# A change to a kernel

A Trainium2 kernel in raw Bass. Each change is traced through the code before it is run; then its result is given, and at the end why.

## The inputs

From the reference program:

~~~python
kernel_name = 'mk_conv_seq_d2_conv_nchw64_r2_2a6a9c'
~~~

The reference program's inputs, by name, type and shape:

~~~text
x: float32 [8, 32, 128, 128]
L0_conv_conv_w: float32 [72, 32]
L0_conv_bn_gamma: float32 [72]
L0_conv_bn_beta: float32 [72]
L0_conv_bn_mean: float32 [72]
L0_conv_bn_var: float32 [72]
L0_conv_lamb_l: float32 [32]
L0_conv_lamb_h: float32 [32]
L0_conv_inside_all: float32 [32, 1, 1]
L1_conv_w1: float32 [32, 32, 20, 20]
~~~

## The kernel

This version passes the check below. Parts that the changes do not touch are left out, as marked.

~~~python
from contextlib import ExitStack
import numpy as np
import concourse.bass as bass
from concourse import mybir
N, C, H = 8, 32, 128
MODES = 20
GROUPS, TAPS = 8, 9
J, Q, S = 4, 3, 2
SQ = S * Q
NP = SQ * 2 * J + 2 * J
NU = 2 * MODES + 4
NEDGE = 2 * (S * MODES + 1)
NDATA = SQ * NU + 2 * NEDGE
KT = TAPS + 1
KROWS = KT * J
PLANE = SQ * MODES
ND, NA, NB = 2 * PLANE, 3 * SQ * 8, 4 * PLANE
NTERM = 9
HALF = 33
NW = 2 * HALF
NF = 21 * 2
TRIPLES = 11
# ... lines 23 to 29 stand in the diff
O_BT = O_BAS + 3 * PLANE
O_TW = O_BT + N * N
O_LH = O_TW + NW
NC128 = O_LH + 3 * H
O_TAB = 0
O_MA = ND + NA + NB
O_MB, O_MC = O_MA + H, O_MA + 2 * H
O_PICK = O_MA + 3 * H
NC40 = O_PICK + GROUPS * TAPS
P_L, P_H, P_IN = 0, C, 2 * C
P_GAMMA = 3 * C
P_BETA, P_MEAN, P_VAR = P_GAMMA + GROUPS, P_GAMMA + 2 * GROUPS, P_GAMMA + 3 * GROUPS
NPAR = P_GAMMA + 4 * GROUPS
def frequency(s, j, q):
    a = min(Q * j + q, MODES // 2)
# ... lines 45 to 47 left out
def gaussian():
    k = np.exp(-0.5 * np.arange(-REACH, REACH + 1, dtype=np.float32) ** 2)
    return (k / k.sum()).astype(np.float64)
def blur_matrix(n):
    k = gaussian()
    m = np.zeros((n, n))
    for o in range(n):
        for i in range(2 * REACH + 1):
            m[o, min(max(o + i - REACH, 0), n - 1)] += k[i]
    return m
def constants():
# ... lines 59 to 87 left out
    for j in range(J):
        for s in range(S):
            for q in range(Q):
                a = frequency(s, j, q)
                ea = np.exp(1j * th * a)
                for b in range(MODES):
# ... lines 94 to 105 left out
                    if a == 0 and bb == 0:
                        d[TAPS, j, 0, s, q, b] = 1
                for di in (-1, 0, 1):
                    for dj in (-1, 1):
                        t, r = (di + 1) * 3 + dj + 1, (0 if dj < 0 else 1)
                        parts = [(r, ea ** di), (2 + r, -1j * ea ** di)]
                        if di:
                            parts.append((4 + (0 if di < 0 else 2) + r, 1 if di < 0 else ea))
                        for k, z in parts:
                            m = ([z, -1j * z * np.conj(ea), -z * np.conj(ea)] if dj < 0
                                 else [-1j * np.conj(ea) * z, z, 1j * z])
                            f[t, j, :, s, q, k] = np.real(m)
    table = np.concatenate([d.reshape(KROWS, ND), f.reshape(KROWS, NA), e.reshape(KROWS, NB)], 1)
    kept = np.concatenate([np.arange(HALF), np.arange(H - HALF, H)])
    tw = np.zeros((2, 2, BPAD, H))
    for b in range(MODES):
# ... lines 122 to 128 stand in the diff
        for a in range(MODES + 1):
            lh[s, s * NF + 2 * a] = rows @ np.cos(th * h * a)
            lh[s, s * NF + 2 * a + 1] = rows @ np.sin(th * h * a)
    wide = np.zeros((128, NC128), np.float32)
    pair = np.zeros((2, H // 2, 2, 2, NP))
    for i in range(2):
        pair[i, :, :, i] = lt.reshape(H // 2, 2, NP)
    wide[:, O_LT:O_RU] = pair.reshape(H, 4 * NP)
    wide[:, O_RU:O_RE] = ru.reshape(H, -1)
    wide[:, O_RE:O_BAS] = re
    wide[:, O_BAS:O_BT] = basis.reshape(1, -1)
    wide[:, O_BT:O_TW] = blur_matrix(N).T.reshape(1, -1)
    wide[:, O_TW:O_LH] = tw
    wide[:, O_LH:] = lh.transpose(1, 0, 2).reshape(128, -1)
# ... lines 143 to 145 left out
    narrow[:, O_MA:O_MB] = own * (t < TAPS)[:, None]
    narrow[:, O_MB:O_MC] = own * (t == TAPS // 2)[:, None]
    narrow[:, O_MC:O_PICK] = -1.0 * own * (t == TAPS)[:, None]
    narrow[:, O_PICK:] = np.tile(t[:, None] == np.arange(TAPS)[None], (1, GROUPS))
    return wide, narrow
def hartley_conv_kernel(nc, x, wide, narrow, params, conv_wt, mix_w, out):
# ... lines 152 to 154 left out
    AX = mybir.AxisListType
    HC = C // 2
    G1 = 8
    NG1 = C // G1
    def view(ap, *dims):
        return bass.AP(tensor=ap.tensor, offset=ap.offset, ap=[ap.ap[0], *[list(d) for d in dims]])
    def from_(n, least):
        return not isinstance(n, int) or n >= least
    ctx = ExitStack()
    with ctx:
        def sb(name, shape):
            return ctx.enter_context(nc.sbuf_tensor(name, shape, fp32))
# ... lines 167 to 181 stand in the diff
        gain = sb("gain", [KROWS, 3, C])
        pick = sb("pick", [KROWS, GROUPS, TAPS])
        kb_mul = sb("kb_mul", [KROWS, 128])
        kb_add = sb("kb_add", [KROWS, 128])
        kb_tmp = sb("kb_tmp", [KROWS, 128])
        kb = sb("kb", [KROWS, 128])
        lf_all = sb("lf_all", [KROWS, GROUPS * TAPS])
        lf = sb("lf", [KROWS, GROUPS])
        lf_bn = sb("lf_bn", [KROWS, GROUPS])
        lf_tanh = sb("lf_tanh", [KROWS, GROUPS])
# ... lines 192 to 203 stand in the diff
        ps = ctx.enter_context(nc.psum_tensor("ps", [128, 8, 512], fp32))
# ... lines 205 to 276 stand in the diff
                    pe.wait_ge(coef_used, m)
# ... lines 278 to 299 stand in the diff
                pe.wait_ge(pool_done, n + 1)
                if from_(n, 1):
                    pe.wait_ge(k_step, (n - 1) * K_LINKS + 1)
# ... lines 303 to 327 stand in the diff
                    for s in range(S):
                        last = nc.tensor.matmul(
                            view(ps[q * C:(q + 1) * C, b // 8, at:at + 1], (1, 2 * J * N)),
                            w_sb[:, (s * Q + q) * MODES + b, :],
                            mixin[:, q * MODES + b, :, 1 - s:3 - s, :], start=(s == 0), stop=(s == 1))
                if b % 8 == 7 or b == MODES - 1:
                    last.then_inc(mix_done, 1)
            def to_columns(n, u):
                pe.wait_ge(modes_act, n + 1)
                pe.wait_ge(modes_dve, n + 1)
                if from_(n, 1):
                    pe.wait_ge(cols_act, n)
                    pe.wait_ge(cols_dve, n)
                for t in range(TRIPLES):
                    last = nc.tensor.matmul(ps[0:3 * NF, B_T + t // 6, (t % 6) * NW:(t % 6 + 1) * NW],
                                            modes[:, u, 3 * t:3 * t + 3, :], const(O_TW, (1, NW)),
                                            start=True, stop=True)
                    if t in (5, TRIPLES - 1):
                        last.then_inc(t_done, 1)
            def to_rows(n, u):
                pe.wait_ge(cols_act, n + 1)
# ... lines 349 to 360 stand in the diff
                to_rows(n - 1, (n - 1) % 2)
            with pe.Fori(1, 3) as it:
                for u in (1, 0):
                    n = it * 2 + (2 - u)
                    to_columns(n, u)
                    to_rows(n - 1, 1 - u)
            to_columns(N - 1, 1)
# ... lines 368 to 377 stand in the diff
                cs, v = quad // 2, quad % 2
                part = slice(32 * quad, 32 * quad + 32)
                for q in range(Q):
                    rows_q = slice(q * C, q * C + C)
                    for s in range(S):
                        js = [j for j in range(J) if (Q * j + q <= MODES // 2 if s == 0
                                                      else 0 < Q * j + q < MODES // 2)]
                        c = Q * js[0] + q
                        at = 2 * ((c if s == 0 else MODES - c) + v) + cs
                        step = 2 * Q if s == 0 else -2 * Q
                        last = copy(view(modes[part, u, 0, at:at + 1], (step, len(js)), (NF, C)),
                                    slot_view(n, rows_q, s * J + js[0], len(js)))
            last.then_inc(sem_done, 1)
        def place_rows(copy, k, u):
            s, t, nt = CHUNKS[k]
            return copy(view(rows[:, u, 3 * t + s, 0:1], (3 * H, nt), (H - HALF, 2), (1, HALF)),
                        view(ps[:, B_F[k % 3], 0:1], (NW, nt), (HALF, 2), (1, HALF)))
        def unmix(copy, bank):
            b0, nb = bank * 8, min(8, MODES - bank * 8)
            copy(view(mixed[:, 0, 0, b0:b0 + 1], (BPAD, J), (S * J * BPAD, N), (1, nb)),
                 view(ps[0:Q * C, bank, 0:1], (2 * N, J), (1, N), (2 * J * N, nb)))
            skip = 0
            if bank == 0:
                skip = 1
                copy(view(mixed[:, 0, J, 0:1], (BPAD, J), (S * J * BPAD, N)),
                     view(ps[0:Q * C, 0, N:N + 1], (2 * N, J), (1, N)))
# ... lines 404 to 443 stand in the diff
            unmix(nc.scalar.copy, 2).then_inc(mixed_act, 1)
            def modes_step(n, u):
                if from_(n, 2):
                    act.wait_ge(t_done, n * 2 - 2)
                place_modes(nc.scalar.copy, (0, 1), n, u, modes_act)
# ... lines 449 to 481 stand in the diff
            nc.vector.tensor_scalar(bn[:, 1, :], par_g[3], 1e-5, None, ALU.add).then_inc(setup, 1)
            nc.vector.scalar_tensor_tensor(gain[:, 0, :], par[:, P_IN:P_IN + C], 1.0, par[:, P_L:P_L + C],
                                           op0=ALU.add, op1=ALU.mult)
            tt(gain[:, 1, :], par[:, P_IN:P_IN + C], par[:, P_L:P_L + C], ALU.mult)
            nc.vector.tensor_scalar(gain[:, 2, :], par[:, P_H:P_H + C], 1.0, None, ALU.add).then_inc(setup, 1)
            dve.wait_ge(root_done, 1)
            nc.vector.reciprocal(lf[:, :], bn[:, 0, :]).then_inc(setup, 1)
            dve.wait_ge(setup, 3)
            def gains(i):
                return view(gain[:, i, 0:1], (0, J), (1, C))
            tt(bn[:, 0, :], par_g[0], lf[:, :], ALU.mult).then_inc(setup, 1)
            tt(view(kb_mul[:, 0:1], (C, J), (1, C)), gains(0),
               view(k_narrow[:, O_MA:O_MA + 1], (C, J), (1, C)), ALU.mult)
            tt(view(kb_add[:, 0:1], (C, J), (1, C)), gains(1),
               view(k_narrow[:, O_MC:O_MC + 1], (C, J), (1, C)), ALU.mult)
            tt(view(kb_tmp[:, 0:1], (C, J), (1, C)), gains(2),
               view(k_narrow[:, O_MB:O_MB + 1], (C, J), (1, C)), ALU.mult).then_inc(setup, 1)
# ... lines 499 to 502 left out
            tt(lf_bn[:, :], par_g[2], bn[:, 0, :], ALU.mult).then_inc(setup, 1)
            dve.wait_ge(setup, 6)
            tt(bn[:, 1, :], par_g[1], lf_bn[:, :], ALU.subtract).then_inc(setup, 1)
            dve.wait_ge(setup, 7)
            def taps(n):
                base = n * K_LINKS
                dve.wait_ge(lf_done, n + 1)
                tt(lf_all[:, :], ps[0:KROWS, B_LF, 0:GROUPS * TAPS],
                   view(pick[:, 0, 0:1], (1, GROUPS * TAPS)), ALU.mult).then_inc(k_step, 1)
                dve.wait_ge(k_step, base + 1)
                tr(lf[:, :], view(lf_all[:, 0:1], (TAPS, GROUPS), (1, TAPS)), AX.X, ALU.add).then_inc(k_step, 1)
                dve.wait_ge(k_step, base + 2)
                tt(lf_bn[:, :], lf[:, :], bn[:, 1, :], ALU.add).then_inc(bn_done, 1)
                dve.wait_ge(tanh_done, n + 1)
                tt(view(kb_tmp[:, 0:1], (C, J), (J, GROUPS), (1, C // GROUPS)),
                   view(lf_tanh[:, 0:1], (0, J), (1, GROUPS), (0, C // GROUPS)),
                   view(kb_mul[:, 0:1], (C, J), (J, GROUPS), (1, C // GROUPS)), ALU.mult).then_inc(k_step, 1)
                dve.wait_ge(k_step, base + 3)
                tt(kb[:, :], kb_tmp[:, :], kb_add[:, :], ALU.add).then_inc(kb_done, 1)
            def combine(m, u):
                base = m * F_LINKS
                entry = lambda at, *dims: view(data[:, u, at:at + 1], *dims)
                low = lambda at, *dims: view(ps[:, B_COEF, at:at + 1], *dims)
                edge = SQ * NU
                dve.wait_ge(coef_done, m + 1)
                dve.wait_ge(data_out, m + 1)
                tt(view(prod_a[:, 0, 0:1], (8 * SQ, 3), (8, SQ), (1, 4)), entry(2 * MODES, (0, 3), (NU, SQ), (1, 4)),
                   low(ND, (8 * SQ, 3), (8, SQ), (1, 4)), ALU.mult)
                tt(view(prod_a[:, 0, 4:5], (8, 3 * SQ), (1, 4)),
                   entry(edge + NEDGE // 2 - 1, (0, 3 * SQ), (NEDGE // 2, 4)),
                   low(ND + 4, (8, 3 * SQ), (1, 4)), ALU.mult).then_inc(f_step, 1)
                tt(view(terms[:, 0, 0:1], (MODES, SQ), (PLANE, 2), (1, MODES)),
                   entry(0, (NU, SQ), (MODES, 2), (1, MODES)),
                   low(0, (MODES, SQ), (PLANE, 2), (1, MODES)), ALU.mult)
                for s in range(S):
                    at = s * Q * MODES
                    last = tt(view(terms[:, 2, at:at + 1], (PLANE, 4), (MODES, Q), (1, MODES)),
                              entry(edge + s * MODES, (NEDGE // 2, 4), (0, Q), (1, MODES)),
                              view(ps[:, B_COEF + 1, at:at + 1], (PLANE, 4), (MODES, Q), (1, MODES)), ALU.mult)
                last.then_inc(coef_used, 1)
                dve.wait_ge(f_step, base + 1)
                tr(coef_a[:, :], prod_a[:, :, :], AX.X, ALU.add).then_inc(f_step, 1)
                dve.wait_ge(f_step, base + 2)
# ... lines 546 to 593 stand in the diff
                place_modes(nc.vector.tensor_copy, (2, 3), n, u, modes_dve)
            def cols_step(n, u):
# ... lines 596 to 624 stand in the diff
            nc.gpsimd.memset(mixin[:, :, :, :, :], 0.0)
            nc.gpsimd.memset(mixed[:, :, :, :], 0.0).then_inc(zeroed, 1)
            nc.gpsimd.memset(modes[:, :, :, :], 0.0)
# ... lines 628 to 640 stand in the diff
                pool.wait_ge(acc_done, n)
# ... lines 642 to 667 stand in the diff
    wide, narrow = constants()
    w1 = np.asarray(inputs["L1_conv_w1"])
    a_at = np.array([[[frequency(s, j, q) for q in range(Q)] for s in range(S)] for j in range(J)])
    b_at = np.array([[column(s, b) for b in range(MODES)] for s in range(S)])
    mix_w = w1[:, :, a_at[:, :, :, None], b_at[None, :, None, :]]
    mix_w = mix_w.transpose(2, 0, 3, 4, 5, 1).reshape(J * C, S * Q * MODES, C)
    edges = [0] * REACH + list(range(C)) + [C - 1] * REACH
    mix_w = np.ascontiguousarray(mix_w[:, :, edges])
    def per_channel(a):
        return np.broadcast_to(np.asarray(a).reshape(1, C), (KROWS, C))
    def per_tap(a):
        a = np.asarray(a).reshape(GROUPS, TAPS).T
# ... lines 680 to 698 left out
~~~

## The check

Each version is built for the chip and then run in the instruction-level simulator with its race detector on. The run must end, and the outputs must be finite and agree with the reference within bounds. A version can fail by a data race, a semaphore race, a deadlock, NaN or inf, wrong values, a read of memory that it has not written, or a refusal by the build. The simulator fills memory that was never written with NaN and refuses most reads of bytes that still belong to an earlier tile.

## Change 1, to the kernel above

~~~diff
--- before.py
+++ after.py
@@ -23,7 +23,8 @@
 BPAD = 32
 REACH = 4
 CPAD = C + 2 * REACH
-WSTEP = S * Q * MODES // N
+WSHARES = N - 2
+WSTEP = S * Q * MODES // WSHARES
 O_LT, O_RU = 0, 4 * NP
 O_RE = O_RU + S * 2 * NU
 O_BAS = O_RE + NEDGE
@@ -122,7 +123,7 @@
         tw[0, 0, b], tw[0, 1, b] = np.cos(th * h * b), -np.sin(th * h * (b + 1))
         tw[1, 0, b], tw[1, 1, b] = -np.sin(th * h * b), -np.cos(th * h * (b + 1))
     rows = blur_matrix(H)
-    tw = (tw.reshape(128, H) @ rows.T)[:, kept] * (0.5 / (H * H))
+    tw = (tw.reshape(128, H) @ rows.T)[:, kept] * (0.5 / (H * H) * gaussian()[-1])
     tw[:, HALF] = 0
     lh = np.zeros((3, 128, H))
     for s in range(3):
@@ -167,15 +168,16 @@
         def sem(name):
             return ctx.enter_context(nc.semaphore(name))
         x_ring = sb("x_ring", [H, 2, C // 2, 2 * H])
+        mixed_t = x_ring[:, 0]
         k_wide = sb("k_wide", [128, NC128])
         k_narrow = sb("k_narrow", [KROWS, NC40])
         par = sb("par", [KROWS, NPAR])
         conv_sb = sb("conv_sb", [C, GROUPS * TAPS])
         w_raw = sb("w_raw", [128, S * Q * MODES, CPAD])
         w_acc = sb("w_acc", [128, WSTEP * C])
-        w_pair = sb("w_pair", [128, 2, REACH, WSTEP, C])
+        w_pair = sb("w_pair", [128, REACH, WSTEP, C])
         w_sb = sb("w_sb", [128, S * Q * MODES, C])
-        y_sb = sb("y_sb", [H, NP, C])
+        y_sb = sb("y_sb", [H, 2, NP, C])
         data = sb("data", [128, 2, NDATA])
         pooled = sb("pooled", [C, 1])
         bn = sb("bn", [KROWS, 2, GROUPS])
@@ -192,12 +194,13 @@
         prod_a = sb("prod_a", [128, 3 * SQ, 8])
         coef_a = sb("coef_a", [128, 3 * SQ])
         terms = sb("terms", [128, NTERM, PLANE])
-        xht = sb("xht", [128, 2, PLANE])
+        xht = sb("xht", [128, PLANE])
+        parts = sb("parts", [128, 2, 2, Q * MODES])
         spread = sb("spread", [128, N, PLANE])
         acc = sb("acc", [128, N, PLANE])
+        idle = sb("idle", [128, 512])
         mixin = sb("mixin", [128, Q * MODES, J, 3, N])
         mixed = sb("mixed", [Q * C, N, S * J, BPAD])
-        mixed_t = sb("mixed_t", [Q * C, N, S * J, C])
         modes = sb("modes", [128, 2, C + 1, NF])
         cols = sb("cols", [3 * NF, 2, TRIPLES, NW])
         rows = sb("rows", [H, 2, C, H])
@@ -205,72 +208,90 @@
         consts_in, params_in, narrow_in, rest_in, weights_in = map(
             sem, ("consts_in", "params_in", "narrow_in", "rest_in", "weights_in"))
         x_in = [sem(f"x_in{i}") for i in range(4)]
-        s1_done, y_out, s2_done, pool_done, data_out = map(
-            sem, ("s1_done", "y_out", "s2_done", "pool_done", "data_out"))
+        x_first, idle_ready = sem("x_first"), sem("idle_ready")
+        s1_done, y_out, s2_first, s2_done, pool_done, data_out = map(
+            sem, ("s1_done", "y_out", "s2_first", "s2_done", "pool_done", "data_out"))
         setup, root_done, lf_done, k_step, bn_done, tanh_done, kb_done = map(
             sem, ("setup", "root_done", "lf_done", "k_step", "bn_done", "tanh_done", "kb_done"))
-        coef_done, coef_used, f_step, xht_done, spread_done, acc_done = map(
-            sem, ("coef_done", "coef_used", "f_step", "xht_done", "spread_done", "acc_done"))
-        pairs_done, blur_step, w_done, odd_done = map(sem, ("pairs_done", "blur_step", "w_done", "odd_done"))
-        zeroed, eo_dve, eo_pool, eo_act, mix_done, mixed_act, mixed_dve = map(
-            sem, ("zeroed", "eo_dve", "eo_pool", "eo_act", "mix_done", "mixed_act", "mixed_dve"))
+        coef_done, coef_used, f_step, parts_done, spread_done, acc_done, last_share = map(
+            sem, ("coef_done", "coef_used", "f_step", "parts_done", "spread_done", "acc_done", "last_share"))
+        pairs_done, blur_step = map(sem, ("pairs_done", "blur_step"))
+        zeroed, mixin_dve, mixin_act, mix_done, mixed_act, mixed_dve = map(
+            sem, ("zeroed", "mixin_dve", "mixin_act", "mix_done", "mixed_act", "mixed_dve"))
         turned, modes_act, modes_dve, t_done, cols_act, cols_dve = map(
             sem, ("turned", "modes_act", "modes_dve", "t_done", "cols_act", "cols_dve"))
         f_done, rows_act, rows_dve = map(sem, ("f_done", "rows_act", "rows_dve"))
         out_done = [sem(f"out_done{i}") for i in range(2)]
         B_DATA, B_LF, B_COEF = 4, 5, 6
         B_T, B_F = 3, (5, 6, 7)
-        K_LINKS, F_LINKS = 3, 3
+        K_LINKS, F_LINKS = 3, 5
         wide_row = k_wide[:, 0:1]
         def const(offset, *dims, rows_=128):
             return view(k_wide[0:rows_, offset:offset + 1], *dims)
         block = ctx.enter_context(nc.Block())
-        CHUNKS = [(s, t, (6 if t == 0 else (5 if s < 2 else 4))) for s in range(3) for t in (0, 6)]
+        CHUNKS = [(s, t, (6 if t == 0 else (5 if s < 2 else 4))) for t in (0, 6) for s in range(3)]
+        FIRST = 18
+        PLACED = (1, 3, 3, 4, 5, 5)
+        ROUND = 5
+        def data_at(sq):
+            if sq == 0:
+                return ps[:, B_LF, GROUPS * TAPS:GROUPS * TAPS + NU]
+            return ps[:, B_DATA, sq * NU:(sq + 1) * NU]
         @block.sync
         def _(sp):
             pairs = x.rearrange("n (k s) (p r) w -> n (s p) k (r w)", s=2, r=2)
-            def load(n, u):
-                for half in range(2):
-                    if from_(n, 2):
-                        sp.wait_ge(s1_done, (n - 2) * NG1 + (half + 1) * NG1 // 2)
-                    sp.dma_start(x_ring[:, u, half * HC // 2:(half + 1) * HC // 2, :],
-                                 pairs[n, :, half * HC // 2:(half + 1) * HC // 2, :]
-                                 ).then_inc(x_in[2 * u + half], 16)
+            def load(n, u, half):
+                if from_(n, 2):
+                    sp.wait_ge(s1_done, (n - 2) * NG1 + (half + 1) * NG1 // 2)
+                sp.dma_start(x_ring[:, u, half * HC // 2:(half + 1) * HC // 2, :],
+                             pairs[n, :, half * HC // 2:(half + 1) * HC // 2, :]).then_inc(x_in[2 * u + half], 16)
             sp.dma_start(k_wide[:, 0:O_BAS], wide[:, 0:O_BAS]).then_inc(consts_in, 16)
-            load(0, 0)
+            sp.dma_start(x_ring[:, 0, 0:HC // 4, :], pairs[0, :, 0:HC // 4, :]).then_inc(x_first, 16)
+            sp.dma_start(x_ring[:, 0, HC // 4:HC // 2, :], pairs[0, :, HC // 4:HC // 2, :]).then_inc(x_in[0], 16)
+            load(0, 0, 1)
+            load(1, 1, 0)
             sp.dma_start(par[:, :], params).then_inc(params_in, 16)
             sp.dma_start(conv_sb[:, :], conv_wt).then_inc(params_in, 16)
             sp.dma_start(k_narrow[:, :], narrow).then_inc(narrow_in, 16)
+            load(1, 1, 1)
             sp.dma_start(k_wide[:, O_BAS:], wide[:, O_BAS:]).then_inc(rest_in, 16)
-            load(1, 1)
+            load(2, 0, 0)
             sp.dma_start(w_raw[:, :, :], mix_w).then_inc(weights_in, 16)
-            for n in range(2, N):
-                load(n, n % 2)
+            load(2, 0, 1)
+            for n in range(3, N):
+                for half in range(2):
+                    load(n, n % 2, half)
             def store(n, u):
-                sp.wait_ge(rows_act, n * 3 + 3)
-                sp.wait_ge(rows_dve, n * 3 + 3)
-                dst = out[bass.ds(n, 1), :, :, :] if not isinstance(n, int) else out[n:n + 1, :, :, :]
-                sp.dma_start(dst.rearrange("a c h w -> h (a c) w"), rows[:, u, :, :]).then_inc(out_done[u], 16)
+                for lo, hi, placed in ((0, FIRST, PLACED[1]), (FIRST, C, ROUND)):
+                    sp.wait_ge(rows_act, n * ROUND + placed)
+                    sp.wait_ge(rows_dve, n * ROUND + placed)
+                    dst = out[bass.ds(n, 1), lo:hi, :, :]
+                    sp.dma_start(dst.rearrange("a c h w -> h (a c) w"), rows[:, u, lo:hi, :]
+                                 ).then_inc(out_done[u], 16)
             with sp.Fori(0, N // 2) as it:
                 for u in range(2):
                     store(it * 2 + u, u)
             for u in range(2):
-                sp.wait_ge(out_done[u], 16 * (N // 2))
+                sp.wait_ge(out_done[u], 32 * (N // 2))
         @block.tensor
         def _(pe):
-            def stage1(n, it, u, groups):
-                for g in groups:
-                    if g % 2 == 0:
-                        pe.wait_ge(x_in[2 * u + g // 2], it * 16 + 16)
-                    if from_(n, 1):
-                        pe.wait_ge(y_out, (n - 1) * NG1 + g + 1)
-                    for i in range(G1 // 2):
-                        for r in range(2):
-                            last = nc.tensor.matmul(ps[:, g, 2 * i * NP:2 * (i + 1) * NP],
-                                                    x_ring[:, u, g * G1 // 2 + i, r * H:(r + 1) * H],
-                                                    const(O_LT + r * 2 * NP, (1, 2 * NP)),
-                                                    start=(r == 0), stop=(r == 1))
-                    last.then_inc(s1_done, 1)
+            def keep_busy(count):
+                for _ in range(count):
+                    nc.tensor.matmul(ps[:, 0, :], idle[:, 0:128], idle[:, :], start=True, stop=True)
+            def stage1(n, it, u, g):
+                if isinstance(n, int) and n == 0 and g == 0:
+                    pe.wait_ge(x_first, 16)
+                elif g % 2 == 0 or (isinstance(n, int) and n == 0):
+                    pe.wait_ge(x_in[2 * u + g // 2], it * 16 + 16)
+                if from_(n, 1):
+                    pe.wait_ge(y_out, (n - 1) * NG1 + g + 1)
+                for i in range(G1 // 2):
+                    for r in range(2):
+                        last = nc.tensor.matmul(ps[:, g, 2 * i * NP:2 * (i + 1) * NP],
+                                                x_ring[:, u, g * G1 // 2 + i, r * H:(r + 1) * H],
+                                                const(O_LT + r * 2 * NP, (1, 2 * NP)),
+                                                start=(r == 0), stop=(r == 1))
+                last.then_inc(s1_done, 1)
             def coefficients(m):
                 pe.wait_ge(kb_done, m + 1)
                 if from_(m, 1):
@@ -278,22 +299,27 @@
                 nc.tensor.matmul(ps[:, B_COEF, 0:ND + NA], kb[:, :], k_narrow[:, 0:ND + NA], start=True, stop=True)
                 nc.tensor.matmul(ps[:, B_COEF + 1, 0:NB], kb[:, :], k_narrow[:, ND + NA:O_MA],
                                  start=True, stop=True).then_inc(coef_done, 1)
-            def stage2(n):
-                pe.wait_ge(y_out, (n + 1) * NG1)
-                if from_(n, 1):
-                    pe.wait_ge(data_out, n)
-                for sq in range(SQ):
-                    for cs in range(2):
-                        nc.tensor.matmul(ps[:, B_DATA, sq * NU:(sq + 1) * NU],
-                                         y_sb[:, (sq * 2 + cs) * J:(sq * 2 + cs + 1) * J, :],
-                                         const(O_RU + ((sq // Q) * 2 + cs) * NU, (1, NU)),
-                                         start=(cs == 0), stop=(cs == 1))
-                for r in range(2):
-                    at = SQ * NU + r * NEDGE
-                    last = nc.tensor.matmul(ps[:, B_DATA, at:at + NEDGE],
-                                            y_sb[:, NP - 2 * J + r * J:NP - J + r * J, :],
-                                            const(O_RE, (1, NEDGE)), start=True, stop=True)
-                last.then_inc(s2_done, 1)
+            def stage2(n, u, quarter):
+                if quarter == 0:
+                    pe.wait_ge(y_out, (n + 1) * NG1)
+                    if from_(n, 1):
+                        pe.wait_ge(data_out, n)
+                if quarter < 3:
+                    for sq in (2 * quarter, 2 * quarter + 1):
+                        for cs in range(2):
+                            last = nc.tensor.matmul(data_at(sq),
+                                                    y_sb[:, u, (sq * 2 + cs) * J:(sq * 2 + cs + 1) * J, :],
+                                                    const(O_RU + ((sq // Q) * 2 + cs) * NU, (1, NU)),
+                                                    start=(cs == 0), stop=(cs == 1))
+                        if sq == 0:
+                            last.then_inc(s2_first, 1)
+                else:
+                    for r in range(2):
+                        at = SQ * NU + r * NEDGE
+                        last = nc.tensor.matmul(ps[:, B_DATA, at:at + NEDGE],
+                                                y_sb[:, u, NP - 2 * J + r * J:NP - J + r * J, :],
+                                                const(O_RE, (1, NEDGE)), start=True, stop=True)
+                    last.then_inc(s2_done, 1)
             def filter_logits(n):
                 if not from_(n, 1):
                     pe.wait_ge(params_in, 32)
@@ -303,25 +329,37 @@
                 nc.tensor.matmul(ps[0:KROWS, B_LF, 0:GROUPS * TAPS], view(pooled[:, 0:1], (0, KROWS)),
                                  conv_sb[:, :], start=True, stop=True).then_inc(lf_done, 1)
             def load_step(n, it, u):
-                stage1(n, it, u, (0,))
-                if from_(n, 1):
-                    coefficients(n - 1)
-                stage1(n, it, u, range(1, NG1))
-                stage2(n)
-                filter_logits(n)
+                stage1(n, it, u, 0)
+                stage2(n - 1, 1 - u, 0)
+                stage1(n, it, u, 1)
+                filter_logits(n - 1)
+                stage2(n - 1, 1 - u, 1)
+                stage1(n, it, u, 2)
+                coefficients(n - 1)
+                stage2(n - 1, 1 - u, 2)
+                stage1(n, it, u, 3)
+                stage2(n - 1, 1 - u, 3)
+            pe.wait_ge(idle_ready, 1)
+            keep_busy(4)
             pe.wait_ge(consts_in, 16)
-            for u in range(2):
-                load_step(u, 0, u)
+            for g in range(NG1):
+                stage1(0, 0, 0, g)
+            load_step(1, 0, 1)
             with pe.Fori(1, N // 2) as it:
                 for u in range(2):
                     load_step(it * 2 + u, it, u)
+            stage2(N - 1, 1, 0)
+            filter_logits(N - 1)
+            for quarter in (1, 2, 3):
+                stage2(N - 1, 1, quarter)
             coefficients(N - 1)
-            pe.wait_ge(w_done, N)
+            keep_busy(6)
             pe.wait_ge(rest_in, 16)
-            pe.wait_ge(odd_done, J)
-            pe.wait_ge(eo_dve, J - 1)
-            pe.wait_ge(eo_pool, 1)
-            pe.wait_ge(eo_act, 1)
+            pe.wait_ge(parts_done, N)
+            keep_busy(8)
+            pe.wait_ge(blur_step, WSHARES * REACH)
+            pe.wait_ge(mixin_dve, 1)
+            pe.wait_ge(mixin_act, 1)
             for b in range(MODES):
                 for q in range(Q):
                     at = (b % 8) * 2 * J * N
@@ -349,12 +387,15 @@
                 pe.wait_ge(cols_dve, n + 1)
                 for k, (s, t, nt) in enumerate(CHUNKS):
                     if k >= 3:
-                        pe.wait_ge(rows_dve if k % 2 == 0 else rows_act, n * 3 + (k - 3) // 2 + 1)
+                        pe.wait_ge(rows_dve if k % 2 == 0 else rows_act, n * ROUND + PLACED[k - 3])
                     elif from_(n, 1):
-                        pe.wait_ge(rows_dve if k % 2 == 0 else rows_act, (n - 1) * 3 + (k + 3) // 2 + 1)
+                        pe.wait_ge(rows_dve if k % 2 == 0 else rows_act, (n - 1) * ROUND + PLACED[k + 3])
                     nc.tensor.matmul(ps[:, B_F[k % 3], 0:nt * NW],
                                      const(O_LH + s * H, (1, H), rows_=3 * NF), cols[:, u, t:t + nt, :],
                                      start=True, stop=True).then_inc(f_done, 1)
+            pe.wait_ge(mixed_dve, 1)
+            pe.wait_ge(mixed_act, 1)
+            keep_busy(5)
             to_columns(0, 0)
             for n in (1, 2):
                 to_columns(n, n % 2)
@@ -368,10 +409,7 @@
             to_rows(N - 2, 0)
             to_rows(N - 1, 1)
         def slot_view(n, part, sj, count):
-            if isinstance(n, int):
-                at = mixed_t[part, n, sj, 0:1]
-            else:
-                at = mixed_t[part, bass.ds(n, 1), sj, 0:1]
+            at = mixed_t[part, bass.ds(n, 1), sj * C:sj * C + 1]
             return view(at, (C, count), (1, C))
         def place_modes(copy, quadrants, n, u, sem_done):
             for quad in quadrants:
@@ -404,40 +442,55 @@
             first, at = MODES - b0 - skip, N + skip * 2 * J * N
             return copy(view(mixed[:, 0, J, first:first + 1], (BPAD, J), (S * J * BPAD, N), (-1, nb - skip)),
                         view(ps[0:Q * C, bank, at:at + 1], (2 * N, J), (1, N), (2 * J * N, nb - skip)))
-        def negate_odd(j):
+        def place_parts(copy, j):
             part = slice(C * j, C * j + C)
-            o, neg = (view(mixin[part, 0, j, e, 0:1], (J * 3 * N, Q * MODES), (1, N)) for e in (0, 2))
-            return nc.scalar.mul(neg, o, -1.0)
-        def odd_even(tt, j, e):
+            return copy(view(mixin[part, 0, j, 0, 0:1], (N, 2), (J * 3 * N, Q * MODES), (1, N)),
+                        view(acc[part, 0, 0:1], (Q * MODES, 2), (1, Q * MODES), (PLANE, N)))
+        def place_minus_odd(j):
             part = slice(C * j, C * j + C)
-            half = Q * MODES
-            a = view(acc[part, 0, 0:1], (1, half), (PLANE, N))
-            b = view(acc[part, 0, half:half + 1], (1, half), (PLANE, N))
-            o = view(mixin[part, 0, j, e, 0:1], (J * 3 * N, half), (1, N))
-            return tt(o, a, b, ALU.add if e == 1 else ALU.subtract)
+            return nc.scalar.mul(view(mixin[part, 0, j, 2, 0:1], (J * 3 * N, Q * MODES), (1, N)),
+                                 view(acc[part, 0, 0:1], (1, Q * MODES), (PLANE, N)), -1.0)
         @block.scalar
         def _(act):
             act.wait_ge(setup, 1)
             nc.scalar.activation(bn[:, 0, :], bn[:, 1, :], ACT.Sqrt).then_inc(root_done, 1)
-            def load_step(n, it, u):
-                for g in range(NG1):
-                    act.wait_ge(s1_done, n * NG1 + g + 1)
-                    nc.scalar.copy(view(y_sb[:, 0, g * G1:g * G1 + 1], (1, G1), (C, NP)),
-                                   view(ps[:, g, 0:1], (NP, G1), (1, NP))).then_inc(y_out, 1)
-                act.wait_ge(s2_done, n + 1)
-                nc.scalar.mul(pooled[:, :], ps[0:C, B_DATA, 0:1], 1.0 / (H * H)).then_inc(pool_done, 1)
-                nc.scalar.copy(data[:, u, :], ps[:, B_DATA, 0:NDATA]).then_inc(data_out, 1)
-                act.wait_ge(bn_done, n + 1)
+            def empty(n, u, g):
+                act.wait_ge(s1_done, n * NG1 + g + 1)
+                nc.scalar.copy(view(y_sb[:, u, 0, g * G1:g * G1 + 1], (1, G1), (C, NP)),
+                               view(ps[:, g, 0:1], (NP, G1), (1, NP))).then_inc(y_out, 1)
+            def pool(m, u):
+                act.wait_ge(s2_first, m + 1)
+                nc.scalar.mul(pooled[:, :], ps[0:C, B_LF, GROUPS * TAPS:GROUPS * TAPS + 1], 1.0 / (H * H)
+                              ).then_inc(pool_done, 1)
+                nc.scalar.copy(data[:, u, 0:NU], data_at(0))
+            def tanh(m):
+                act.wait_ge(bn_done, m + 1)
                 nc.scalar.activation(lf_tanh[:, :], lf_bn[:, :], ACT.Tanh).then_inc(tanh_done, 1)
-            for u in range(2):
-                load_step(u, 0, u)
+            def keep_data(m, u):
+                act.wait_ge(s2_done, m + 1)
+                nc.scalar.copy(data[:, u, NU:], ps[:, B_DATA, NU:NDATA]).then_inc(data_out, 1)
+            def load_step(n, u):
+                empty(n, u, 0)
+                pool(n - 1, 1 - u)
+                empty(n, u, 1)
+                tanh(n - 1)
+                empty(n, u, 2)
+                empty(n, u, 3)
+                keep_data(n - 1, 1 - u)
+            for g in range(NG1):
+                empty(0, 0, g)
+            load_step(1, 1)
             with act.Fori(1, N // 2) as it:
                 for u in range(2):
-                    load_step(it * 2 + u, it, u)
+                    load_step(it * 2 + u, u)
+            pool(N - 1, 1)
+            tanh(N - 1)
+            keep_data(N - 1, 1)
+            act.wait_ge(last_share, 1)
+            act.wait_ge(zeroed, 2)
             for j in range(J):
-                act.wait_ge(odd_done, j + 1)
-                last = negate_odd(j)
-            last.then_inc(eo_act, 1)
+                place_minus_odd(j)
+            place_parts(nc.scalar.copy, J - 1).then_inc(mixin_act, 1)
             act.wait_ge(mix_done, 1)
             unmix(nc.scalar.copy, 0)
             act.wait_ge(mix_done, 3)
@@ -449,33 +502,35 @@
             def cols_step(n, u):
                 act.wait_ge(t_done, n * 2 + 1)
                 nc.scalar.copy(cols[:, u, 0:6, :], ps[0:3 * NF, B_T, 0:6 * NW]).then_inc(cols_act, 1)
-            def rows_step(n, u):
+            def rows_step(n, u, it):
+                if from_(it, 1):
+                    act.wait_ge(out_done[u], it * 32)
                 for k in (0, 2, 4):
                     act.wait_ge(f_done, n * 6 + k + 1)
-                    if k == 0 and from_(n, 2):
-                        act.wait_ge(out_done[u], ((n - u) // 2 if isinstance(n, int) else 0) * 16)
-                    place_rows(nc.scalar.copy, k, u).then_inc(rows_act, 1)
+                    place_rows(nc.scalar.copy, k, u).then_inc(
+                        rows_act, PLACED[k] - (PLACED[k - 2] if k >= 2 else 0))
             act.wait_ge(turned, 1)
             modes_step(0, 0)
             modes_step(1, 1)
             cols_step(0, 0)
+            act.wait_ge(turned, 2)
             for n in (1, 2):
                 modes_step(n + 1, (n + 1) % 2)
                 cols_step(n, n % 2)
-                rows_step(n - 1, (n - 1) % 2)
+                rows_step(n - 1, (n - 1) % 2, 0)
             with act.Fori(1, 3) as it:
                 for u in (1, 0):
                     n = it * 2 + (2 - u)
                     modes_step(n + 1, 1 - u)
                     cols_step(n, u)
-                    act.wait_ge(out_done[1 - u], it * 16)
-                    rows_step(n - 1, 1 - u)
+                    rows_step(n - 1, 1 - u, it)
             cols_step(N - 1, 1)
-            rows_step(N - 2, 0)
-            rows_step(N - 1, 1)
+            for n in (N - 2, N - 1):
+                rows_step(n, n % 2, n // 2)
         @block.vector
         def _(dve):
             tt, tr = nc.vector.tensor_tensor, nc.vector.tensor_reduce
+            nc.vector.memset(idle[:, :], 0.5).then_inc(idle_ready, 1)
             dve.wait_ge(params_in, 32)
             dve.wait_ge(narrow_in, 16)
             par_g = [par[:, o:o + GROUPS] for o in (P_GAMMA, P_BETA, P_MEAN, P_VAR)]
@@ -546,48 +601,64 @@
                 tt(view(terms[:, 6, 0:1], (MODES, 3 * SQ), (1, MODES)), view(coef_a[:, 0:1], (1, 3 * SQ), (0, MODES)),
                    const(O_BAS, (MODES, 3 * SQ), (1, MODES)), ALU.mult).then_inc(f_step, 1)
                 dve.wait_ge(f_step, base + 3)
+                tr(xht[:, :], view(terms[:, 0, 0:1], (1, PLANE), (PLANE, NTERM)), AX.X, ALU.add).then_inc(f_step, 1)
+                dve.wait_ge(f_step, base + 4)
                 if from_(m, 2):
                     dve.wait_ge(acc_done, m - 1)
-                tr(xht[:, u, :], view(terms[:, 0, 0:1], (1, PLANE), (PLANE, NTERM)), AX.X, ALU.add).then_inc(xht_done, 1)
+                half = Q * MODES
+                tt(parts[:, u, 0, :], xht[:, 0:half], xht[:, half:], ALU.subtract).then_inc(f_step, 1)
+                tt(parts[:, u, 1, :], xht[:, 0:half], xht[:, half:], ALU.add).then_inc(parts_done, 1)
             weight = [float(w) for w in gaussian()[REACH:]]
-            def blur_weights(n, u):
-                lo = w_raw[:, n * WSTEP, REACH:REACH + 1] if isinstance(n, int) else \
-                    w_raw[:, bass.ds(n * WSTEP, 1), REACH:REACH + 1]
-                to = w_sb[:, n * WSTEP, 0:1] if isinstance(n, int) else w_sb[:, bass.ds(n * WSTEP, 1), 0:1]
-                to = view(to, (1, WSTEP * C))
-                dve.wait_ge(pairs_done, (n + 1) * REACH)
-                nc.vector.tensor_scalar(w_acc[:, :], view(lo, (CPAD, WSTEP), (1, C)), weight[0], None,
-                                        ALU.mult).then_inc(blur_step, 1)
+            def blur_weights(share):
+                lo = w_raw[:, bass.ds(share * WSTEP, 1), REACH:REACH + 1]
+                to = view(w_sb[:, bass.ds(share * WSTEP, 1), 0:1], (1, WSTEP * C))
                 for k in range(1, REACH + 1):
-                    dve.wait_ge(blur_step, n * REACH + k)
-                    last = nc.vector.scalar_tensor_tensor(
-                        to if k == REACH else w_acc[:, :], view(w_pair[:, u, k - 1, 0, 0:1], (1, WSTEP * C)),
-                        weight[k], w_acc[:, :], op0=ALU.mult, op1=ALU.add)
-                    last.then_inc(w_done if k == REACH else blur_step, 1)
-            def load_step(n, it, u):
-                if from_(n, 1):
-                    combine(n - 1, 1 - u)
-                taps(n)
-                blur_weights(n, u)
+                    dve.wait_ge(pairs_done, share * REACH + k)
+                    if k > 1:
+                        dve.wait_ge(blur_step, share * REACH + (k - 1))
+                    nc.vector.scalar_tensor_tensor(
+                        to if k == REACH else w_acc[:, :],
+                        view(lo, (CPAD, WSTEP), (1, C)) if k == 1 else w_acc[:, :],
+                        weight[k - 1] / weight[k],
+                        view(w_pair[:, k - 1, 0, 0:1], (1, WSTEP * C)),
+                        op0=ALU.mult, op1=ALU.add).then_inc(blur_step, 1)
+            def load_step(m, u):
+                combine(m, u)
+                taps(m + 1)
+                blur_weights(m)
             dve.wait_ge(rest_in, 16)
-            for u in range(2):
-                load_step(u, 0, u)
-            with dve.Fori(1, N // 2) as it:
+            taps(0)
+            dve.wait_ge(weights_in, 16)
+            for m in range(2):
+                load_step(m, m)
+            with dve.Fori(1, N // 2 - 1) as it:
                 for u in range(2):
-                    load_step(it * 2 + u, it, u)
-            combine(N - 1, 1)
-            dve.wait_ge(acc_done, N)
+                    load_step(it * 2 + u, u)
+            taps(N - 1)
+            for m in (N - 2, N - 1):
+                combine(m, m % 2)
+            dve.wait_ge(acc_done, N - 1)
+            dve.wait_ge(parts_done, N)
+            dve.wait_ge(f_step, N * F_LINKS)
+            share = blur_matrix(N)[:, N - 1]
+            for k in np.flatnonzero(share):
+                last = nc.vector.scalar_tensor_tensor(
+                    acc[:, int(k), :], view(parts[:, 1, 0, 0:1], (1, PLANE)), float(share[k]), acc[:, int(k), :],
+                    op0=ALU.mult, op1=ALU.add)
+            last.then_inc(last_share, 1)
+            dve.wait_ge(last_share, 1)
             dve.wait_ge(zeroed, 2)
-            for j in range(J):
-                odd_even(tt, j, 0).then_inc(odd_done, 1)
             for j in range(J - 1):
-                odd_even(tt, j, 1).then_inc(eo_dve, 1)
+                last = place_parts(nc.vector.tensor_copy, j)
+            last.then_inc(mixin_dve, 1)
             dve.wait_ge(mix_done, 2)
             unmix(nc.vector.tensor_copy, 1).then_inc(mixed_dve, 1)
             dve.wait_ge(mixed_dve, 1)
             dve.wait_ge(mixed_act, 1)
-            nc.vector.transpose(view(mixed_t[:, 0, 0, 0:1], (1, N * S * J * C)),
-                                view(mixed[:, 0, 0, 0:1], (1, N * S * J * C))).then_inc(turned, 1)
+            def turn(lo, hi):
+                size = (hi - lo) * S * J * C
+                nc.vector.transpose(view(mixed_t[0:Q * C, lo, 0:1], (1, size)),
+                                    view(mixed[:, lo, 0, 0:1], (1, size))).then_inc(turned, 1)
             def modes_step(n, u):
                 if from_(n, 2):
                     dve.wait_ge(t_done, n * 2 - 2)
@@ -596,29 +667,33 @@
                 dve.wait_ge(t_done, n * 2 + 2)
                 nc.vector.tensor_copy(cols[:, u, 6:TRIPLES, :],
                                       ps[0:3 * NF, B_T + 1, 0:(TRIPLES - 6) * NW]).then_inc(cols_dve, 1)
-            def rows_step(n, u):
+            def rows_step(n, u, it):
+                if from_(it, 1):
+                    dve.wait_ge(out_done[u], it * 32)
                 for k in (1, 3, 5):
                     dve.wait_ge(f_done, n * 6 + k + 1)
-                    place_rows(nc.vector.tensor_copy, k, u).then_inc(rows_dve, 1)
+                    place_rows(nc.vector.tensor_copy, k, u).then_inc(
+                        rows_dve, PLACED[k] - (PLACED[k - 2] if k >= 2 else 0))
+            turn(0, 2)
             dve.wait_ge(turned, 1)
             modes_step(0, 0)
             modes_step(1, 1)
             cols_step(0, 0)
+            turn(2, N)
+            dve.wait_ge(turned, 2)
             for n in (1, 2):
                 modes_step(n + 1, (n + 1) % 2)
                 cols_step(n, n % 2)
-                rows_step(n - 1, (n - 1) % 2)
+                rows_step(n - 1, (n - 1) % 2, 0)
             with dve.Fori(1, 3) as it:
                 for u in (1, 0):
                     n = it * 2 + (2 - u)
                     modes_step(n + 1, 1 - u)
                     cols_step(n, u)
-                    dve.wait_ge(out_done[1 - u], it * 16)
-                    rows_step(n - 1, 1 - u)
+                    rows_step(n - 1, 1 - u, it)
             cols_step(N - 1, 1)
             for n in (N - 2, N - 1):
-                dve.wait_ge(out_done[n % 2], (n // 2) * 16)
-                rows_step(n, n % 2)
+                rows_step(n, n % 2, n // 2)
         @block.gpsimd
         def _(pool):
             tt = nc.gpsimd.tensor_tensor
@@ -628,13 +703,11 @@
             nc.gpsimd.memset(rows[:, :, :, :], 0.0).then_inc(zeroed, 1)
             pool.wait_ge(rest_in, 16)
             def spread_step(n, u):
-                pool.wait_ge(xht_done, n + 1)
-                src = view(xht[:, u, 0:1], (0, N), (1, PLANE))
-                if isinstance(n, int):
-                    at = k_wide[:, O_BT + n * N:O_BT + n * N + 1]
-                else:
-                    at = k_wide[:, bass.ds(n * N + O_BT, 1)]
-                weight = view(at, (1, N), (0, PLANE))
+                pool.wait_ge(parts_done, n + 1)
+                pool.wait_ge(f_step, (n + 1) * F_LINKS)
+                src = view(parts[:, u, 0, 0:1], (0, N), (1, PLANE))
+                weight = view(k_wide[:, bass.ds(n * N + O_BT, 1)] if not isinstance(n, int) else
+                              const(O_BT + n * N, (1, 1)), (1, N), (0, PLANE))
                 if not from_(n, 1):
                     tt(acc[:, :, :], src, weight, ALU.mult).then_inc(acc_done, 1)
                     return
@@ -642,26 +715,24 @@
                 tt(spread[:, :, :], src, weight, ALU.mult).then_inc(spread_done, 1)
                 pool.wait_ge(spread_done, n)
                 tt(acc[:, :, :], acc[:, :, :], spread[:, :, :], ALU.add).then_inc(acc_done, 1)
-            def pair_step(n, u):
-                if from_(n, 2):
-                    pool.wait_ge(w_done, n - 1)
-                for k in range(1, REACH + 1):
-                    lo, hi = (w_raw[:, n * WSTEP, REACH + d:REACH + d + 1] if isinstance(n, int) else
-                              w_raw[:, bass.ds(n * WSTEP, 1), REACH + d:REACH + d + 1] for d in (-k, k))
-                    tt(w_pair[:, u, k - 1, :, :], view(lo, (CPAD, WSTEP), (1, C)),
-                       view(hi, (CPAD, WSTEP), (1, C)), ALU.add).then_inc(pairs_done, 1)
-            def load_step(n, u):
-                pair_step(n, u)
-                spread_step(n, u)
+            def pair_step(share, distances):
+                for k in distances:
+                    if from_(share, 1):
+                        pool.wait_ge(blur_step, (share - 1) * REACH + k)
+                    lo, hi = (view(w_raw[:, bass.ds(share * WSTEP, 1), REACH + d:REACH + d + 1], (CPAD, WSTEP), (1, C))
+                              for d in (-k, k))
+                    tt(w_pair[:, k - 1, :, :], lo, hi, ALU.add).then_inc(pairs_done, 1)
+            def load_step(m, u):
+                pair_step(m, (1, 2))
+                spread_step(m, u)
+                pair_step(m, (3, 4))
             pool.wait_ge(weights_in, 16)
             for u in range(2):
                 load_step(u, u)
-            with pool.Fori(1, N // 2) as it:
+            with pool.Fori(1, N // 2 - 1) as it:
                 for u in range(2):
                     load_step(it * 2 + u, u)
-            pool.wait_ge(acc_done, N)
-            pool.wait_ge(zeroed, 2)
-            odd_even(tt, J - 1, 1).then_inc(eo_pool, 1)
+            spread_step(N - 2, 0)
 def kernel(**inputs):
     import concourse.bacc as bacc
     from concourse.bass_utils import run_bass_kernel_spmd
~~~

### Trace

1. The diff, in order.
- Constants: WSHARES = 6, WSTEP = 120//6 = 20; `tw` is scaled by `gaussian()[-1]`.
- Buffers: `mixed_t` aliases `x_ring[:, 0]`; `w_pair` is single; `y_sb` is doubled; `xht` is single; `parts` and `idle` are new.
- Semaphores: x_first, idle_ready, s2_first, parts_done, last_share, mixin_dve and mixin_act are new; w_done, xht_done, odd_done and eo_* go. F_LINKS = 5.
- CHUNKS is reordered, with FIRST, PLACED and ROUND. `data_at(0)` moves to bank 5, columns 72..115.
- SP: loads by half, two stores per image.
- PE: `keep_busy` on bank 0; stage2(n-1) is interleaved with stage1(n).
- ACT: `empty`, `pool`, `tanh`, `keep_data`; mixin placement.
- DVE: `parts`, new blur, last share, split `turn`.
- Pool: spreads 0..6, pair shares 0..5.

2. Space per partition: w_acc +640, w_pair 15360 to 10240, y_sb +7168, xht -480, parts +960, idle +2048, mixed_t -8192. The net is -2976 bytes, so space closes.

3. Alias: `x_ring[:, 0]` is [128,16,256]. One mixed_t image is S*J*C = 256 elements, and eight fit. Does `turn` overwrite live input? DVE has waited on mix_done, raised by PE after all stage1 matmuls. MATMULs complete in program order, and PE had waited for every x load. This closes.

4. Input loads. Image 0 group 0 reads k 0..3 after `x_first`; group 1 reads 4..7 after x_in[0] >= 16. Load(2,0,0) waits s1_done >= 2, then x_in[0] reaches 32, as `it*16+16` asks at it=1. Load(2,0,1) waits 4, and load(1,1,1) precedes it. No cycle.

5. y_sb. `empty(n,u,0)` waits s1_done 4n+1; PE issues stage1(n,0) after stage2(n-2,3), the last reader of slot u. Closed by PE order.

6. `data[:,u]` reuse: `pool(m)` waits s2_first m+1. Before stage2(m,0), PE ran coefficients(m-1), waiting coef_used m-1, raised by combine(m-2) after its last data read. Closed.

7. DVE and Pool. combine: f_step 5m+1..5m+5, `parts_done` after it; spread waits both. For m=2 the slot waits acc_done 1, which is spread(0). Blur shares: DVE m = 0,1, then 2..5; Pool runs the same six. Pool's pair k of share 1 waits blur_step k, the link that read that slot. The fourth link ends at 24, which PE awaits. Arithmetic: the successive ratios give (sum w*x)/w4, and `tw` carries w4. Closed.

8. Could DVE deadlock? combine(m) needs coefficients(m) and keep_data(m), both in load_step(m+1). taps(m+1) needs filter_logits(m+1) in load_step(m+2), which needs only pool(m+1) and taps(m). Blur(m) pairs 3 and 4 follow spread(m), fed by combine(m). No cycle. The last share adds `blur_matrix(N)[:,7]`, rows 3..7, after acc_done 7; parts slot 1 is image 7. `place_parts` sends the difference to e=0 and the sum to e=1; `place_minus_odd` fills e=2. ACT waits last_share and zeroed 2. Closed.

9. Output. rows_act goes 1, 3, 5 per round; rows_dve 3, 4, 5. PE k=3 waits act 1, k=4 dve 3, k=5 act 3, next k=0 dve 4, k=1 act 5, k=2 dve 5; each names the right bank's reader. The Trainium skill's overview says compute semaphores increment by 1, yet here increments are 2 and 3. The printed code does not show whether `then_inc` refuses a larger count, so this stays a small build risk. Chunks 0..2 cover channels 0..17, matching FIRST. Stores add 32 per image; rows image 2 waits 32, image 4 waits 64, image 6 waits 96. Closed.

10. `keep_busy` writes bank 0. The first call waits idle_ready, before stage1. Those after coefficients(7) follow `y_out >= 32`, so ACT has emptied bank 0. The last waits mixed_act, raised after unmix bank 0 on the same queue. Closed.

11. Bank 5 now has two tenants: logits in 0..71 and `data_at(0)` in 72..115. Writers are PE stage2 quarter 0 and filter_logits; readers are ACT `pool` and DVE `taps`. Can stage2(n,0) meet DVE's logits read of n-1? It waits data_out n, raised by keep_data(n-1) after tanh(n-1), which waited bn_done, raised after that read. Ordered.

12. Can filter_logits meet ACT? The ACT lines are `nc.scalar.mul(pooled..., ps[0:C, B_LF, ...]).then_inc(pool_done, 1)` and then `nc.scalar.copy(data[:, u, 0:NU], data_at(0))`, which has no increment. PE has `pe.wait_ge(pool_done, n + 1)`, then a matmul into `ps[0:KROWS, B_LF, 0:72]`. pool_done covers the multiply only. The copy reads 128 partitions of bank 5, quadrants 0 and 1 included, while the matmul writes partitions 0..39 there. The other waits are k_step (n-1)*3+1, a DVE event of the previous image, and params_in at n=0. Neither orders the copy. The next order over it comes at y_out or data_out, later than filter_logits.

13. Does distance save it? In load_step, stage1(n,1) sits between, so the copy probably ends first; that is timing, not order. At the tail, `stage2(N - 1, 1, 0)` is followed directly by `filter_logits(N - 1)`. PE can stand at pool_done 8 while ACT finishes the multiply; then matmul and copy start together.

14. The DVE read of the logits waits lf_done only, so it too is unordered with the ACT copy in bank 5. The bytes are disjoint, but the Trainium skill's PSUM page says any two engines in one bank and quadrant collide whatever the columns, reads against reads included. Before the change the copy read bank 4 and filter_logits wrote bank 5, so the overlap is new.

15. Weighing: input, ring, blur, output and deadlock counts close. The one definite hole is the ACT copy of `data_at(0)` in bank 5 against the filter_logits matmul and the DVE read, ordered by nothing for every image and likeliest to overlap at image 7. The remaining doubt is whether the detector counts by bank or by byte; the check names a bank conflict as a race. The increments of 2 and 3 rank second. The forecast is a PSUM bank conflict.

Verdict before the run: it fails with a data race (chance of passing: 42 in 100).

### Result

The version failed with a data race.

~~~text
PsumBankConflict: PSUM bank conflict (core 0): PE WRITE(ps) and the earlier Activation READ(ps) both use PSUM bank 5, partitions 0-31, and nothing orders them: the earlier instruction is Activation instruction #8 and engine PE is only synchronized with Activation instructions through #7.
Prior Instruction I-807 : ACT TensorCopy out=[dt.float32@data_set:[[856, 128], [1, 44]]] in=[dt.float32@ps_set+2632:[[4096, 128], [1, 44]]] 
Current Instruction I-210 :  PE Matmult wait:S[pool_done]>=1 out=[dt.float32@ps_set+2560:[[4096, 40], [1, 72]]] in=[dt.float32@conv_sb_set:[[72, 32], [1, 72]], dt.float32@pooled_set:[[1, 32], [0, 40]]] start_tensor_calc=True stop_tensor_calc=True tile_size=(32, 64) tile_position=(0, 0)  update:S[lf_done]++1
~~~

## Trying a fix

Step 12 found this. Activation #7 is the `pooled` multiply that raises `pool_done`; #8 is the uncounted `data_at(0)` copy, I-807, reading 44 columns. PE matmul I-210 waits only `pool_done` >= 1. Moving the increment to the copy covers both reads, and `lf_done` carries that to step 14's DVE read.

~~~diff
--- before.py
+++ after.py
@@ -461,7 +461,6 @@
             def pool(m, u):
                 act.wait_ge(s2_first, m + 1)
-                nc.scalar.mul(pooled[:, :], ps[0:C, B_LF, GROUPS * TAPS:GROUPS * TAPS + 1], 1.0 / (H * H)
-                              ).then_inc(pool_done, 1)
-                nc.scalar.copy(data[:, u, 0:NU], data_at(0))
+                nc.scalar.mul(pooled[:, :], ps[0:C, B_LF, GROUPS * TAPS:GROUPS * TAPS + 1], 1.0 / (H * H))
+                nc.scalar.copy(data[:, u, 0:NU], data_at(0)).then_inc(pool_done, 1)
             def tanh(m):
                 act.wait_ge(bn_done, m + 1)
~~~

`pool_done` still rises once per image, so no count changes, and the copy needs nothing that `filter_logits` supplies, so no cycle arises. The multiply precedes the copy in the Activation queue, so `pooled` stays covered. Bank 5's next data write still waits `data_out`. The run stopped at image 0, so a second fault in the later phases, such as the rewritten output or blur links, could still show; that is the main doubt. Chance of passing: 77 in 100.

The patched version passed the check.

The pass confirms that one increment on the copy orders both bank 5 readers, and it shows no second fault behind the first; the patched version was not run on a chip. The patch cures the fault. It gives up the overlap of the `data_at(0)` copy with the logits matmul and with DVE's logits read, which accesses to one bank and quadrant do not allow.

## Why change 1 failed

The deciding rule is in the message and the Trainium skill's PSUM page: accesses by two engines to one bank and quadrant need ordering whatever the columns. An increment on the multiply says nothing of an instruction issued after it.

Before the change, the copy read `B_DATA` (bank 4) while the logits matmul wrote bank 5, so no order was needed between them.

By that page a chip is exposed too, with `PSUM_COLLISION` and wrong read data if the two overlap; not run.

The trace in hindsight. Step 12 decided it, naming the exact pair and the missing cover of `pool_done`; step 14 supplied the rule. One detail of step 12 is false: the next order over the copy comes at `kb_done`, before `y_out` or `data_out`, since `coefficients(n - 1)` waits `kb_done`, which follows `tanh_done`, and the tanh follows the copy in the Activation queue. That is still later than `filter_logits`, so the finding stands. Step 15 also says that the check names a bank conflict as a race; the printed check does not name one, and it is the result that counts it as a data race. The result settles the doubt of step 15: the detector counts by bank and partitions, since the reported column ranges, 0 to 71 and 72 to 115, do not meet. The message gives the pair at `pool_done` >= 1, image 0, not the tail that step 13 thought likeliest; that step spoke of timing, which the check does not need. The pass settles the step 9 doubt: increments of 2 and 3 remain in the patched version and are accepted by build and simulator. The second unordered pair, the DVE logits read against the ACT copy in step 14, is ordered in the patched version.

To carry over. When a PSUM region moves into a bank that another matmul writes, list every access to the moved region and check that each is ordered, before or after, against every access by another engine to the same bank and quadrants, even where the columns are disjoint. Where a semaphore gives that order, its increment must come at or after the access it is to cover.
